# A change to a kernel

A Trainium2 kernel in raw Bass. Each change is traced through the code before it is run; then its result is given, and at the end why.

## The inputs

From the reference program:

~~~python
kernel_name = 'mk_cond_resid_d2_seqx_r4_ea204d'
_drawn_inputs = setup_inputs
def setup_inputs(seed: int=0):
    np.random.seed(seed)
    _w = jnp.asarray
    def _rec_inputs():
        import jax
        import jax.numpy as jnp
        _rk = jax.random.key(seed)
        x = -0.000125 + 0.9999 * jax.random.normal(jax.random.fold_in(_rk, 1), (16, 256, 512), jnp.float32)
        _lenS = 256 - jax.random.randint(jax.random.fold_in(_rk, 7), (16,), 0, max(1, 256 // 4) + 1, jnp.int32)
        _lenS2 = 256 - jax.random.randint(jax.random.fold_in(_rk, 8), (16,), 0, max(1, 256 // 4) + 1, jnp.int32)
        cond_2048 = 0.000782532 + 0.100527 * jax.random.normal(jax.random.fold_in(_rk, 11), (16, 512), jnp.float32)
        return (x, cond_2048)
    x, cond_2048 = _rec_inputs()
    def _L0_cond_setup():
        import jax, jax.numpy as jnp
        import numpy as np
        key = jax.random.key(seed)
        k1, k2 = jax.random.split(key)
        B, T, C, K = (4, 1024, 512, 4)
        x = jax.random.normal(k1, (B, T, C), dtype=jnp.float32)
        w = jax.random.normal(k2, (K, 1, C), dtype=jnp.float32) * 0.1
        return {'x': x, 'w': w}
    _L0_cond_all = _L0_cond_setup()
    _L0_cond_in = {k: v for k, v in _L0_cond_all.items() if k in ()}
    del _L0_cond_all
    def _L1_cond_setup():
        import jax, jax.numpy as jnp
        import numpy as np
        B, T, D = (16, 128, 512)
        key = jax.random.key(seed)
        k0, k1, k2, k3 = jax.random.split(key, 4)
        scale = 1.0 / np.sqrt(D)
        return {'initial_state': jax.random.normal(k0, (B, D), jnp.float32), 'inputs': jax.random.normal(k1, (B, T, D), jnp.float32), 'W_ih': jax.random.normal(k2, (D, 3 * D), jnp.float32) * scale, 'W_hh': jax.random.normal(k3, (D, 3 * D), jnp.float32) * scale, 'b_ih': jnp.zeros((3 * D,), jnp.float32), 'b_hh': jnp.zeros((3 * D,), jnp.float32)}
    _L1_cond_all = _L1_cond_setup()
    _L1_cond_in = {k: v for k, v in _L1_cond_all.items() if k in ('W_ih', 'W_hh', 'b_ih', 'b_hh')}
    del _L1_cond_all
    return {'x': x, 'cond_2048': cond_2048, 'L1_cond_W_ih': _L1_cond_in['W_ih'], 'L1_cond_W_hh': _L1_cond_in['W_hh'], 'L1_cond_b_ih': _L1_cond_in['b_ih'], 'L1_cond_b_hh': _L1_cond_in['b_hh']}
def setup_inputs(seed=0):
    import zlib
    import numpy as np
    out = dict(_drawn_inputs(seed))
    spreads = {'L1_cond_b_ih': (0.0, 0.1), 'L1_cond_b_hh': (0.0, 0.1)}
    factors = {}
    for name, (base, spread) in spreads.items():
        noise = np.random.default_rng([zlib.crc32(name.encode()), seed]).standard_normal(out[name].shape)
        drawn = base * np.exp(spread * noise) if base else spread * noise
        out[name] = jnp.asarray(drawn.astype(out[name].dtype))
    for name, factor in factors.items():
        out[name] = (out[name] * factor).astype(out[name].dtype)
    return out
~~~

## The kernel

This version passes the check below. Parts that the changes do not touch are left out, as marked.

~~~python
import concourse.bass as bass
from concourse import mybir
from contextlib import ExitStack
F32 = mybir.dt.float32
BF16 = mybir.dt.bfloat16
ALU = mybir.AluOpType
ACT = mybir.ActivationFunctionType
P = 128
J, C, D = 4, 4, 32
B, T, F = 16, 256, 512
K = 16
CB = C * B
H = 2
CH = C // H
HB = CH * B
G = 2 * CH
TB = 16
NB = T // TB
BANDED = range(1, C)
NQ = P // G
W2 = 2 * TB
LONG = [(a, min(a + W2, T)) for a in range(W2 + TB, T, W2)]
KEEP = 144
LAP = K - 1 + W2
QT = 4
NT = TB // QT
TAPS = 3 * K
FEW = 4
WARM = 6
LATE = 22
IDLE = {0: 2, 1: 3}
AHEAD = {0: 3}
M2 = T // 2
RZ, IN, END = CH * D, 3 * CH * D, 4 * CH * D
Q = 3
FAST = 4
M0 = 2 * FAST
LAST = T // 4 - 1
FORM = (1, 13)
STORES = [(n * TB, (n + 1) * TB) for n in range(NB - 1)] + [(T - 16, T - 8), (T - 8, T - 2), (T - 2, T - 1)]
def build(nc, x, cond, w_ih, w_hh, b_ih, b_hh, out):
    assert J * D == P
    ctx = ExitStack()
    with ctx:
        def sb(name, shape, dt=F32):
            return ctx.enter_context(nc.sbuf_tensor(name, shape, dt))
        def pb(name, n=512):
            return ctx.enter_context(nc.psum_tensor(name, [P, n], F32))
        def sem(name):
            return ctx.enter_context(nc.semaphore(name))
        def halves(name):
            return [sem(f"{name}{f}") for f in range(H)]
        x1 = sb("x1", [P, C, KEEP * B])
        xs = sb("xs", [P, C, TB * B])
        xw = {c: sb(f"xw{c}", [P, NQ, 2, B]) for c in BANDED}
        tz = {c: sb(f"tz{c}", [P, NQ, G * K]) for c in BANDED}
# ... lines 57 to 59 left out
        wih = sb("wih", [P, C, 3 * C, P])
# ... lines 61 to 65 left out
        bc = sb("bc", [P, H, END])
        pre = sb("pre", [P, B])
        zeros = sb("zeros", [P, 512], BF16)
        wt = sb("wt", [P, 4, CH, 6, P])
        sx = sb("sx", [P, 2, 4, CH, 2 * B])
        base = sb("base", [P, END + IN])
        delta = sb("delta", [P, IN])
        e27 = sb("e27", [P, 2, IN])
        e4 = sb("e4", [P, IN])
        q21 = sb("q21", [P, END])
        q12 = sb("q12", [P, END])
        q22 = sb("q22", [P, END])
# ... lines 78 to 84 left out
        pg = [[pb(f"pg{q}{f}") for f in range(H)] for q in range(Q)]
        pcv = [pb(f"pcv{q}") for q in range(2)]
        scratch = nc.dram_tensor("taps", (P, C, TAPS), F32)
# ... lines 88 to 95 left out
        s_early = sem("s_early")
# ... lines 97 to 110 left out
        s_c3 = sem("s_c3")
        s_ev = sem("s_ev")
        s_long = sem("s_long")
        s_cv = sem("s_cv")
        s_x1 = sem("s_x1")
        s_seed = halves("s_seed")
        s_gi = halves("s_gi")
        s_tin = halves("s_tin")
        s_gh = halves("s_gh")
        s_trz = halves("s_trz")
        s_tn = halves("s_tn")
# ... lines 122 to 127 left out
        s_prep = sem("s_prep")
        s_wt = sem("s_wt")
        s_sx = sem("s_sx")
        s_open = sem("s_open")
        s_base = sem("s_base")
        s_p1 = sem("s_p1")
        s_p67 = sem("s_p67")
        s_p5 = sem("s_p5")
        s_e27 = sem("s_e27")
        s_e4 = sem("s_e4")
        s_q21 = sem("s_q21")
        s_q12 = sem("s_q12")
        s_q22 = sem("s_q22")
        s_o = sem("s_o")
# ... lines 142 to 148 left out
        def chunks(a):
            return a.rearrange("p (c b) -> p c b", b=B)
        def x1_of(c, a, b):
            return x1[:, c, a % KEEP * B:(a % KEEP + b - a) * B]
        def window(k):
            return xb[k % 2]
        def products(t):
            ahead = [(2 * H + f) * C + c for c in AHEAD.values() for f in range(H)]
            return [q for q in range(2 * H * C + C * t, 2 * H * C + C * (t + 1)) if q < H * C * M0 and q not in ahead]
        total, stage = pcv
        def inputs(t):
            return range(t + 2, min(t + 3, T))
        def share(total, steps, t):
            a, b = steps
            return range(total * min(max(t - a, 0), b - a) // (b - a), total * min(max(t + 1 - a, 0), b - a) // (b - a))
        ROUNDS = {1: 4, 2: 6, 3: 9}
        TURNED = {1: 5, 2: 7, 3: 10}
        EARLY = {1: 2, 2: 2, 3: 2, 4: 3, 6: 3, 8: 2, 9: 2}
        SPANS = [(a - W2 - 4, a - 4) for a, _ in LONG]
        BAND = {1: 0, 2: 2, 3: 4}
        WINDOWS = {1: (1, 3), 2: (3, 5), 3: (5, 7)}
        PIECES = 4
        FIRST = [(lag, c) for lag in range(FEW) for c in range(C - 1)]
        REST = [(lag, c) for lag in range(K) for c in range(C - 1)]
        EVERY = [(lag, c) for c in range(C) for lag in range(K)]
        LEFT, RIGHT, WHOLE = 0, 1, 2
        LONGS = 3 * W2
        def arriving(k, c):
            at = SPANS[k][0] + W2 // C * c
            return (at - 3, at - 1) if k == c == 0 else (at - 6, at - 2)
        def convolved(t, chunks=C):
            k = sum(a <= t for a, _ in LONG) - 1
            return LONGS * k + LONGS // C * chunks
        def block_of(m, c):
            return x1_of(slice(CH * c, CH * (c + 1)), 2 * m, 2 * m + 2)
        def ready(g):
            return FAST <= g <= LAST
        @block.sync
        def _(sp):
            def band(c, g):
                if c == BANDED[0] and g == 0:
                    sp.wait_ge(s_scr, 16)
                    sp.wait_ge(s_band, len(BANDED))
                sp.dma_start(tz[c][W2 * g:W2 * (g + 1), :, g * K:(g + 1) * K],
                             bass.AP(scratch, (g * C + c) * TAPS, [[1, W2], [G * C * TAPS, NQ], [1, K]])
                             ).then_inc(s_tz[c], 16)
# ... lines 195 to 254 left out
        def _(pool):
# ... lines 256 to 264 left out
            pool.tensor_scalar(cpad[:, :, 2 * K - 1:2 * K], cpad[:, :, 2 * K - 1:2 * K], 1.0, None,
                               ALU.add).then_inc(s_cp, 1)
            pool.memset(an[:, :, :, :], 0.0).then_inc(s_zero, 1)
            pool.memset(rz[:, :, :, :, :], 0.0).then_inc(s_zero, 1)
# ... lines 269 to 271 left out
            for c in BANDED:
                pool.memset(tz[c][:, :, :], 0.0).then_inc(s_band, 1)
            pool.wait_ge(s_first, len(FIRST) + len(REST))
            pool.memset(base[:, END:], 0.0).then_inc(s_prep, 1)
            pool.tensor_copy(base[:, 0:END], bc[:, 0, :]).then_inc(s_prep, 1)
            pool.tensor_copy(q21[:, 0:RZ], bc[:, 0, 0:RZ]).then_inc(s_prep, 1)
            pool.tensor_copy(q12[:, 0:RZ], bc[:, 1, 0:RZ]).then_inc(s_prep, 1)
            pool.tensor_copy(q22[:, 0:RZ], bc[:, 1, 0:RZ]).then_inc(s_prep, 1)
            pool.tensor_tensor(delta[:, :], bc[:, 1, RZ:END], bc[:, 0, RZ:END], ALU.subtract).then_inc(s_prep, 1)
            def add_out(t):
                for f in range(H):
                    pool.wait_ge(s_h[f], t + 2)
                o = x1_of(slice(None), t, t + 1)
                pool.tensor_tensor(o, o, h_of(t, slice(None)), ALU.add).then_inc(s_o, 1)
            def weights(n):
                i, g = divmod(n, 3)
                if i >= 2:
                    pool.wait_ge(s_wt, 3 * (i - 2) + g + 1 if i == 2 else 3 * 2 + g + 1)
                def part(c, f):
                    return wih[:, CH * c:CH * (c + 1), C * g + CH * f:C * g + CH * (f + 1), :]
                def form(i):
                    return wt[:, i, :, CH * g:CH * (g + 1), :]
                a, b = [(part(0, 1), part(0, 0)), (part(1, 1), part(0, 1)),
                        (part(1, 1), form(0)), (part(1, 0), form(2))][i]
                pool.tensor_tensor(form(i), a, b, ALU.subtract).then_inc(s_wt, 1)
            def mixed(g, i):
                n = 4 * (g - FAST)
                into = sx[:, g % 2]
                if i == 0:
                    if 4 * g >= LONG[0][0]:
                        pool.wait_ge(s_long, convolved(4 * g, CH))
                    else:
                        pool.wait_ge(s_early, K)
                        pool.wait_ge(s_x1, NT)
                    pool.tensor_tensor(into[:, 2], block_of(2 * g, 0), block_of(2 * g + 1, 0),
                                       ALU.subtract).then_inc(s_sx, 1)
                elif i == 1:
                    if 4 * g >= LONG[0][0]:
                        pool.wait_ge(s_long, convolved(4 * g))
                    else:
                        pool.wait_ge(s_x1, NT * len(BANDED))
                    pool.tensor_tensor(into[:, 0], block_of(2 * g + 1, 0), block_of(2 * g + 1, 1),
                                       ALU.add).then_inc(s_sx, 1)
                elif i == 2:
                    pool.wait_ge(s_sx, n + 2)
                    pool.tensor_tensor(into[:, 1], into[:, 0], block_of(2 * g, 0), ALU.subtract).then_inc(s_sx, 1)
                elif i == 3:
                    pool.wait_ge(s_sx, n + 3)
                    pool.tensor_tensor(into[:, 3], block_of(2 * g, 1), into[:, 1], ALU.subtract).then_inc(s_sx, 1)
            def between(t):
                pool.wait_ge(s_h[1], t + 1)
                r, g = t % 4, t // 4 + 1
                if r == 3 and ready(g + 1):
                    mixed(g + 1, 0)
                n = g - FAST + 1
                if r == 0 and ready(g):
                    mixed(g, 1)
                    mixed(g, 2)
                elif r == 1 and ready(g):
                    mixed(g, 3)
                    pool.wait_ge(s_e27, n)
                    pool.tensor_tensor(q21[:, RZ:END], e27[:, 0, :], e27[:, 1, :], ALU.add).then_inc(s_q21, 1)
                elif r == 2 and ready(g):
                    pool.wait_ge(s_e4, n)
                    pool.tensor_tensor(q12[:, RZ:END], e4[:, :], delta[:, :], ALU.add).then_inc(s_q12, 1)
                    pool.wait_ge(s_q12, n)
                    pool.tensor_tensor(q22[:, RZ:END], q12[:, RZ:END], e27[:, 1, :], ALU.add).then_inc(s_q22, 1)
                if FORM[0] <= t < FORM[1]:
                    if t == FORM[0]:
                        for c in range(C):
                            pool.wait_ge(s_wih[c], 16)
                    weights(t - FORM[0])
            for t in range(T):
                if t:
                    between(t)
                for f in range(H):
# ... lines 348 to 358 left out
        def _(pe):
            def product(q):
                m, f, c = q // (H * C), q // C % H, q % C
                if m < 2 and f == 0:
                    pe.wait_ge(s_wih[c], 16)
                if m < 2 and c < C - 1:
                    pe.wait_ge(s_first, len(FIRST))
                if c == (C - 1 if m == 2 else 0):
                    pe.wait_ge(s_seed[f], m + 1)
                if FEW <= 2 * m and c == 0:
                    pe.wait_ge(s_first, len(FIRST) + len(REST))
                for j in range(J):
                    i = pe.matmul(pg[m % Q][f][D * j:D * (j + 1), RZ:END], x1_of(c, 2 * m, 2 * m + 2),
                                  wih[:, c, :, :].rearrange("p (g k) (j d) -> p j g k d", g=3, j=J)
                                  [:, j, :, f * CH:(f + 1) * CH],
                                  start=False, stop=True, skip_group_check=True)
                if c == (C - 2 if m == 2 else C - 1):
                    i.then_inc(s_gi[f], 1)
            def p1(g):
                pe.wait_ge(s_base, g - FAST + 1)
                if 4 * g >= LONG[0][0]:
                    pe.wait_ge(s_long, convolved(4 * g, CH))
                else:
                    pe.wait_ge(s_x1, NT)
                    pe.wait_ge(s_early, K)
                for c in range(CH):
                    i = times(stage, RZ, x1_of(c, 4 * g, 4 * g + 2), c, 0)
                i.then_inc(s_p1, 1)
            def times(out, at, left, c, f, part=slice(0, CH)):
                for j in range(J):
                    i = pe.matmul(out[D * j:D * (j + 1), at:at + IN].rearrange("p (g k d) -> p g k d", g=3, d=D)[:, :, part, :],
                                  left,
                                  wih[:, c, :, :].rearrange("p (g f k) (j d) -> p j f g k d", g=3, f=H, j=J)
                                  [:, j, f, :, part, :],
                                  start=False, stop=True, skip_group_check=True)
                return i
            def times_formed(out, at, left, n, c, part=slice(0, CH)):
                for j in range(J):
                    i = pe.matmul(out[D * j:D * (j + 1), at:at + IN].rearrange("p (g k d) -> p g k d", g=3, d=D)[:, :, part, :],
                                  left,
                                  wt[:, n, c, :, :].rearrange("p (g k) (j d) -> p j g k d", g=3, j=J)
                                  [:, j, :, part, :],
                                  start=False, stop=True, skip_group_check=True)
                return i
            def p2(g, c, part):
                pe.wait_ge(s_seed[0], 2 * g + 1)
                return times(pg[2 * g % Q][0], RZ, x1_of(CH + c, 4 * g, 4 * g + 2), CH + c, 0, part)
            def p3(g):
                pe.wait_ge(s_seed[1], 2 * g + 1)
                pe.wait_ge(s_sx, 4 * (g - FAST) + 4)
                for c in range(CH):
                    i = times(pg[2 * g % Q][1], RZ, sx[:, g % 2, 3, c, :], CH + c, 1)
                i.then_inc(s_gi[1], 1)
            def p4(g, c, part):
                pe.wait_ge(s_seed[0], 2 * g + 2)
                if g == FAST:
                    pe.wait_ge(s_wt, 12)
                return times_formed(pg[(2 * g + 1) % Q][0], RZ, x1_of(CH + c, 4 * g + 2, 4 * g + 4), 3, c, part)
            def p5(g):
                pe.wait_ge(s_e27, g - FAST + 1)
                for c in range(CH):
                    i = times_formed(stage, RZ, sx[:, g % 2, 0, c, :], 0, c)
                i.then_inc(s_p5, 1)
            def p6(g):
                pe.wait_ge(s_sx, 4 * (g - FAST) + 3)
                for c in range(CH):
                    i = times_formed(stage, RZ, sx[:, g % 2, 1, c, :], 2, c)
                i.then_inc(s_p67, 1)
            def p7(g, c):
                pe.wait_ge(s_base, g - FAST + 1)
                pe.wait_ge(s_sx, 4 * (g - FAST) + 1)
                return times_formed(stage, END, sx[:, g % 2, 2, c, :], 1, c)
            ALL, FRONT, BACK = slice(0, CH), slice(0, 1), slice(1, CH)
            def group(t):
                r, g = t % 4, t // 4 + 1
                if r == 0 and ready(g):
                    pe.wait_ge(s_seed[0], 2 * g + 1)
                    p7(g, 1)
                    p6(g)
                    p2(g, 0, FRONT)
                if r == 1 and ready(g):
                    p5(g)
                    p2(g, 0, BACK)
                    p2(g, 1, ALL).then_inc(s_gi[0], 1)
                if r == 2 and ready(g):
                    p4(g, 0, ALL)
                    p4(g, 1, FRONT)
                    p3(g)
                if r == 3 and ready(g):
                    p4(g, 1, BACK).then_inc(s_gi[0], 1)
                if r == 3 and ready(g + 1):
                    p7(g + 1, 0)
                    p1(g + 1)
            def recur(t, f, c):
                for j in range(J):
                    i = pe.matmul(pg[t // 2 % Q][f][D * j:D * (j + 1), 0:IN],
                                  hp[:, t % 2, 2 * c + 1 - t % 2:2 * c + 3 - t % 2, :, 1].rearrange("p u b -> p (u b)"),
                                  whh[:, c, 0:3 * F].rearrange("p (g j f n) -> p j f g n", g=3, j=J, f=H)[:, j, f],
                                  start=False, stop=True, skip_group_check=True)
                return i
# ... lines 459 to 525 left out
            for t in range(1, T):
                m = t // 2
                pe.wait_ge(s_h[0], t + 1)
                recur(t, 0, 0)
                recur(t, 0, 1)
                if t % 2 == 0:
                    pe.wait_ge(s_tin[1], m + 1)
                recur(t, 1, 0)
                pe.wait_ge(s_h[1], t + 1)
                recur(t, 0, 2)
                recur(t, 0, 3).then_inc(s_gh[0], 1)
                recur(t, 1, 1)
                recur(t, 1, 2)
                recur(t, 1, 3).then_inc(s_gh[1], 1)
                if t % 2:
                    pe.wait_ge(s_tin[0], min(m + 2, M2))
                for c in range(C):
                    for q in products(t)[c:c + 1]:
                        product(q)
# ... lines 545 to 548 left out
                if t == 4 * FAST - 6:
                    pe.wait_ge(s_early, K)
                    pe.matmul(stage[:, :], zeros[:, 0:P], zeros[:, :], start=True, stop=True).then_inc(s_open, 1)
                if t == 4 * FAST - 5:
                    pe.wait_ge(s_wt, 9)
                group(t)
        @block.scalar
        def _(act):
            def seed(m, f):
# ... lines 558 to 560 left out
                else:
                    act.wait_ge(s_tn[f], 2 * (m - Q) + 2)
                act.activation(pg[m % Q][f][:, 0:END], bc[:, f, :], ACT.Copy).then_inc(s_seed[f], 1)
            def fill(m, f, source):
                act.wait_ge(s_tn[f], 2 * (m - Q) + 2)
                act.activation(pg[m % Q][f][:, 0:END], source, ACT.Copy).then_inc(s_seed[f], 1)
            def staged(t):
                r, g = t % 4, t // 4 + 1
                n = g - FAST + 1
                if r == 0 and ready(g):
                    act.wait_ge(s_p1, n)
                    fill(2 * g, 0, stage[:, 0:END])
                if r == 0 and ready(g - 1):
                    act.wait_ge(s_q22, n - 1)
                    fill(2 * g - 1, 1, q22[:, :])
                if r == 1 and ready(g):
                    act.wait_ge(s_p67, n)
                    act.activation(e27[:, :, :].rearrange("p s n -> p (s n)"), stage[:, RZ:END + IN],
                                   ACT.Copy).then_inc(s_e27, 1)
                if r == 2 and ready(g):
                    act.wait_ge(s_p5, n)
                    act.activation(e4[:, :], stage[:, RZ:END], ACT.Copy).then_inc(s_e4, 1)
                    act.wait_ge(s_q21, n)
                    fill(2 * g + 1, 0, q21[:, :])
                    act.wait_ge(s_q12, n)
                    fill(2 * g, 1, q12[:, :])
                if r == 3 and ready(g + 1):
                    if g + 1 == FAST:
                        act.wait_ge(s_open, 1)
                        act.wait_ge(s_prep, 6)
                    act.activation(stage[:, 0:END + IN], base[:, :], ACT.Copy).then_inc(s_base, 1)
            act.dma_start(bih[:, :], b_ih).then_inc(s_small, 16)
            act.dma_start(bhh[:, :], b_hh).then_inc(s_small, 16)
            act.wait_ge(s_cp, 3)
# ... lines 595 to 597 left out
            for lag in range(K):
                act.activation(diagonal(lag), eye[:, :], ACT.Copy, scale=cnd[:, C - 1, K - 1 - lag:K - lag]).then_inc(s_dg, 1)
            for m in range(Q):
                for f in range(H):
# ... lines 602 to 624 left out
        def _(dve):
# ... lines 626 to 659 left out
            def tapped(t):
                return [(k, t - at) for k, (at, to) in enumerate(SPANS) if at <= t < to]
# ... lines 662 to 680 left out
            def transpose_in(m, f):
                if f == 0 or m < M0:
                    dve.wait_ge(s_gi[f], m + 1)
                elif m % 2 == 0:
                    dve.wait_ge(s_gi[f], M0 + (m - M0) // 2 + 1)
                else:
                    dve.wait_ge(s_seed[f], m + 1)
                dve.transpose(gn[:, m % 2, :, f, :, :, 1].rearrange("p u c b -> p c u b"),
                              pg[m % Q][f][:, IN:END]).then_inc(s_tin[f], 1)
            def transpose_rz(t, f):
                dve.wait_ge(s_gh[f], t + 1)
                dve.transpose(gt[:, f, :, :].rearrange("p c r -> p (c r)"),
                              pg[t // 2 % Q][f][:, RZ:IN]).then_inc(s_trz[f], 1)
            def transpose_n(t, f):
                dve.transpose(gn[:, t // 2 % 2, :, f, :, :, 0].rearrange("p u c b -> p c u b"),
                              pg[t // 2 % Q][f][:, 0:RZ]).then_inc(s_tn[f], 1)
            def scan_n(t, f):
                dve.wait_ge(s_rz[f], t + 1)
                dve.wait_ge(s_tn[f], t + 1)
                dve.wait_ge(s_tin[f], t // 2 + 1)
                dve.tensor_tensor_scan(an[:, f].rearrange("p n s -> p (n s)"),
                                       rz[:, f, 0].rearrange("p n s -> p (n s)"),
                                       gn[:, t // 2 % 2, t % 2, f].rearrange("p c b s -> p (c b s)"),
                                       0.0, ALU.mult, ALU.add).then_inc(s_an[f], 1)
            def scan_h(t, f):
                dve.wait_ge(s_n[f], t + 1)
                dve.wait_ge(s_zh[f], t + 1)
                dve.wait_ge(s_zc[f], t + 1)
                if t > 1:
                    dve.wait_ge(s_o, t - 1)
                a, n = 2 * f * CH + 1, 2 * CH - 1
                dve.tensor_tensor_scan(hp[:, (t + 1) % 2, a:a + n].rearrange("p c b s -> p (c b s)"),
                                       zcp[:, f, 0:n].rearrange("p c b s -> p (c b s)"),
                                       nzh[:, f, 0:n].rearrange("p c b s -> p (c b s)"),
                                       0.0, ALU.mult, ALU.add).then_inc(s_h[f], 1)
# ... lines 716 to 744 left out
            for t in range(T):
# ... lines 746 to 748 left out
                    transpose_in(i // H, i % H)
                scan_n(t, 0)
                transpose_rz(t, 1)
                transpose_n(t, 1)
                scan_h(t, 0)
                scan_n(t, 1)
                for k, i in tapped(t):
                    long(k, i, LEFT)
# ... lines 757 to 771 left out
def kernel(x, cond_2048, L1_cond_W_ih, L1_cond_W_hh, L1_cond_b_ih, L1_cond_b_hh):
# ... lines 773 to 789 left out
    args = [nc.dram_tensor(n, a.shape, F32, kind="ExternalInput").ap() for n, a in arrays.items()]
    out = nc.dram_tensor("out", (P, C, T * B), F32, kind="ExternalOutput").ap()
# ... lines 792 to 796 left out
~~~

## The check

Each version is built for the chip and then run in the instruction-level simulator with its race detector on. The run must end, and the outputs must be finite and agree with the reference within bounds. A version can fail by a data race, a semaphore race, a deadlock, NaN or inf, wrong values, a read of memory that it has not written, or a refusal by the build. The simulator fills memory that was never written with NaN and refuses most reads of bytes that still belong to an earlier tile. The race detector takes semaphore waits and drains, with what follows from them, as order. Queue order serves between TensorE's matmuls and transposes, except in the row-tile case below; on another engine it does not order a compute instruction's write after an earlier compute instruction's read, whatever the distance. It also counts as data races, when nothing orders them, two engines on one PSUM bank and 32-partition quadrant, reads included; two matmuls from different row tiles of one tiling mode into one bank and quadrant; and two Pool instructions in which different Q7 cores both read or both write the same 16 partitions, the cores being counted from each operand's start partition. A wait on an engine's compute instruction covers its earlier compute instructions. Most reads of SBUF or PSUM bytes last written under another tensor's name are refused, padding included.

## Change 1, to the kernel above

~~~diff
--- before.py
+++ after.py
@@ -37,6 +37,9 @@
 M0 = 2 * FAST
 LAST = T // 4 - 1
 FORM = (1, 13)
+DEEP = 10
+DEEP_FORM = [13, 15, 16, 17, 19, 20, 21, 23]
+HALF = IN // 2
 STORES = [(n * TB, (n + 1) * TB) for n in range(NB - 1)] + [(T - 16, T - 8), (T - 8, T - 2), (T - 2, T - 1)]
 def build(nc, x, cond, w_ih, w_hh, b_ih, b_hh, out):
     assert J * D == P
@@ -67,11 +70,20 @@
         pre = sb("pre", [P, B])
         zeros = sb("zeros", [P, 512], BF16)
         wt = sb("wt", [P, 4, CH, 6, P])
-        sx = sb("sx", [P, 2, 4, CH, 2 * B])
-        base = sb("base", [P, END + IN])
-        delta = sb("delta", [P, IN])
-        e27 = sb("e27", [P, 2, IN])
-        e4 = sb("e4", [P, IN])
+        sx = tz[BANDED[0]][:, :, :].rearrange("p q n -> p (q n)")[:, 4 * 3 * P:].rearrange("p (s i c n) -> p s i c n", s=2, i=4, c=CH)
+        flat = xs[:, :, :].rearrange("p c n -> p (c n)")
+        base = flat[:, 0:END + IN]
+        delta = flat[:, END + IN:END + 2 * IN]
+        jb = flat[:, END + 2 * IN:END + 4 * IN].rearrange("p (k n) -> p k n", k=2)
+        lt = [tz[c][:, :, :].rearrange("p q n -> p (q n)")[:, 0:4 * 3 * P].rearrange("p (n g x) -> p n g x", n=4, x=P)
+              for c in BANDED[:2]]
+        spare = tz[BANDED[2]][:, :, :].rearrange("p q n -> p (q n)")
+        ev = spare[:, 0:4 * IN].rearrange("p (s n) -> p s n", s=2)
+        s3 = spare[:, 4 * IN:6 * IN].rearrange("p (k q c n) -> p k q c n", k=3, q=2, c=CH)
+        sl = spare[:, 6 * IN:6 * IN + 4 * P].rearrange("p (k s i n) -> p k s i n", k=2, s=2, i=4)
+        sd = sb("sd", [P, 2, 2 * (END + IN) + 2 * P])
+        jd = sb("jd", [P, 2, HALF])
+        e7 = tz[BANDED[1]][:, :, :].rearrange("p q n -> p (q n)")[:, 4 * 3 * P:4 * 3 * P + IN]
         q21 = sb("q21", [P, END])
         q12 = sb("q12", [P, END])
         q22 = sb("q22", [P, END])
@@ -135,6 +147,13 @@
         s_p5 = sem("s_p5")
         s_e27 = sem("s_e27")
         s_e4 = sem("s_e4")
+        s_e7 = sem("s_e7")
+        s_front = sem("s_front")
+        s_back = sem("s_back")
+        s_lt = sem("s_lt")
+        s_s3 = sem("s_s3")
+        s_sl = sem("s_sl")
+        s_d = sem("s_d")
         s_q21 = sem("s_q21")
         s_q12 = sem("s_q12")
         s_q22 = sem("s_q22")
@@ -157,7 +176,7 @@
             return [q for q in range(2 * H * C + C * t, 2 * H * C + C * (t + 1)) if q < H * C * M0 and q not in ahead]
         total, stage = pcv
         def inputs(t):
-            return range(t + 2, min(t + 3, T))
+            return range(t + 1, min(t + 3, T)) if t % 2 else range(0)
         def share(total, steps, t):
             a, b = steps
             return range(total * min(max(t - a, 0), b - a) // (b - a), total * min(max(t + 1 - a, 0), b - a) // (b - a))
@@ -183,6 +202,33 @@
             return x1_of(slice(CH * c, CH * (c + 1)), 2 * m, 2 * m + 2)
         def ready(g):
             return FAST <= g <= LAST
+        def deep(g):
+            return DEEP <= g <= LAST
+        def job(g):
+            return DEEP - 3 <= g <= LAST - 3
+        def jobs(g):
+            return g - (DEEP - 3) + 1
+        def pair_of(g):
+            return (0, g + 3) if g % 2 else (1, g + 2)
+        def formed(g, i):
+            before = 4 * (min(g, DEEP) - FAST) + 3 * max(g - DEEP, 0)
+            return before + {3: 1, 1: 2, 2: 3, 4: 4}[i] - (1 if deep(g) else 0)
+        def raw(kind, g, grp, c):
+            if kind:
+                return s3[:, g // 2 % 3, grp, c, :]
+            return x1_of(c, 4 * (g + grp), 4 * (g + grp) + 2)
+        def column_half(a, k):
+            return a.rearrange("p (g k d) -> p g k d", g=3, d=D)[:, :, k, :]
+        def seed_of(g):
+            return sd[:, g // 2 % 2, g % 2 * (END + IN):(g % 2 + 1) * (END + IN)]
+        def seed_part(kind, g, k):
+            return column_half(seed_of(g)[:, RZ + kind * IN:RZ + (kind + 1) * IN], k)
+        def seed_pair(kind, g):
+            at, step = RZ + kind * IN + D, END + IN - D
+            both = sd[:, g // 2 % 2, at:at + 2 * step].rearrange("p (s y) -> p s y", y=step)[:, :, 0:IN]
+            return both.rearrange("p s (g k d) -> p s g k d", g=3, d=D)[:, :, :, 0, :]
+        def threes(a):
+            return a.rearrange("p (g d) -> p g d", d=D)
         @block.sync
         def _(sp):
             def band(c, g):
@@ -272,12 +318,21 @@
             for c in BANDED:
                 pool.memset(tz[c][:, :, :], 0.0).then_inc(s_band, 1)
             pool.wait_ge(s_first, len(FIRST) + len(REST))
+            pool.wait_ge(s_c3, 1)
             pool.memset(base[:, END:], 0.0).then_inc(s_prep, 1)
             pool.tensor_copy(base[:, 0:END], bc[:, 0, :]).then_inc(s_prep, 1)
+            pool.memset(jb[:, :, :], 0.0).then_inc(s_prep, 1)
+            pool.memset(jd[:, :, :], 0.0).then_inc(s_prep, 1)
             pool.tensor_copy(q21[:, 0:RZ], bc[:, 0, 0:RZ]).then_inc(s_prep, 1)
             pool.tensor_copy(q12[:, 0:RZ], bc[:, 1, 0:RZ]).then_inc(s_prep, 1)
             pool.tensor_copy(q22[:, 0:RZ], bc[:, 1, 0:RZ]).then_inc(s_prep, 1)
             pool.tensor_tensor(delta[:, :], bc[:, 1, RZ:END], bc[:, 0, RZ:END], ALU.subtract).then_inc(s_prep, 1)
+            pool.wait_ge(s_prep, 4)
+            pool.tensor_copy(threes(jb[:, 0, 0:HALF]), column_half(bc[:, 0, RZ:END], 0)).then_inc(s_prep, 1)
+            pool.tensor_tensor(threes(jd[:, 0, :]), column_half(bc[:, 0, RZ:END], 1), column_half(bc[:, 0, RZ:END], 0),
+                               ALU.subtract).then_inc(s_prep, 1)
+            for g in range(4):
+                pool.tensor_copy(seed_of(g)[:, 0:RZ], bc[:, 0, 0:RZ]).then_inc(s_prep, 1)
             def add_out(t):
                 for f in range(H):
                     pool.wait_ge(s_h[f], t + 2)
@@ -294,15 +349,29 @@
                 a, b = [(part(0, 1), part(0, 0)), (part(1, 1), part(0, 1)),
                         (part(1, 1), form(0)), (part(1, 0), form(2))][i]
                 pool.tensor_tensor(form(i), a, b, ALU.subtract).then_inc(s_wt, 1)
+            def deep_weights(n):
+                kind, i = n // 4, [1, 0, 2, 3][n % 4]
+                def part(c, k):
+                    if kind:
+                        return wt[:, 1, c, :, :].rearrange("p (g k) n -> p g k n", k=CH)[:, :, k, :]
+                    return wih[:, c, :, :].rearrange("p (g f k) n -> p f g k n", g=3, f=H)[:, 0, :, k, :]
+                def form(i):
+                    return lt[kind][:, i]
+                if i >= 2:
+                    pool.wait_ge(s_lt, n)
+                a, b = [(part(0, 1), part(0, 0)), (part(1, 1), part(0, 1)),
+                        (part(1, 1), form(0)), (part(1, 0), form(2))][i]
+                pool.tensor_tensor(form(i), a, b, ALU.subtract).then_inc(s_lt, 1)
+            def front_chunks_ready(g):
+                if 4 * g >= LONG[0][0]:
+                    pool.wait_ge(s_long, convolved(4 * g, CH))
+                else:
+                    pool.wait_ge(s_early, K)
+                    pool.wait_ge(s_x1, NT)
             def mixed(g, i):
-                n = 4 * (g - FAST)
                 into = sx[:, g % 2]
-                if i == 0:
-                    if 4 * g >= LONG[0][0]:
-                        pool.wait_ge(s_long, convolved(4 * g, CH))
-                    else:
-                        pool.wait_ge(s_early, K)
-                        pool.wait_ge(s_x1, NT)
+                if i == 3:
+                    front_chunks_ready(g)
                     pool.tensor_tensor(into[:, 2], block_of(2 * g, 0), block_of(2 * g + 1, 0),
                                        ALU.subtract).then_inc(s_sx, 1)
                 elif i == 1:
@@ -313,34 +382,91 @@
                     pool.tensor_tensor(into[:, 0], block_of(2 * g + 1, 0), block_of(2 * g + 1, 1),
                                        ALU.add).then_inc(s_sx, 1)
                 elif i == 2:
-                    pool.wait_ge(s_sx, n + 2)
+                    pool.wait_ge(s_sx, formed(g, 1))
                     pool.tensor_tensor(into[:, 1], into[:, 0], block_of(2 * g, 0), ALU.subtract).then_inc(s_sx, 1)
+                elif i == 4:
+                    pool.wait_ge(s_sx, formed(g, 2))
+                    pool.tensor_tensor(into[:, 3], block_of(2 * g, 1), into[:, 1], ALU.subtract).then_inc(s_sx, 1)
+            def differences(g):
+                front_chunks_ready(g)
+                two = x1[:, 0:CH, 4 * g % KEEP * B:(4 * g % KEEP + 8) * B].rearrange("p c (q i n) -> p q c i n", q=2, i=2)
+                pool.tensor_tensor(s3[:, g // 2 % 3], two[:, :, :, 0, :], two[:, :, :, 1, :],
+                                   ALU.subtract).then_inc(s_s3, 1)
+            def deep_mixed(at, i):
+                kind, g = pair_of(at)
+                into, n = sl[:, kind, g // 2 % 2], 4 * (jobs(at) - 1)
+                if i == 1:
+                    if kind:
+                        pool.wait_ge(s_s3, (g - DEEP) // 2 + 1)
+                    else:
+                        front_chunks_ready(g)
+                    pool.tensor_tensor(into[:, 0], raw(kind, g, 1, 0), raw(kind, g, 1, 1), ALU.add).then_inc(s_sl, 1)
+                elif i == 2:
+                    pool.wait_ge(s_sl, n + 1)
+                    pool.tensor_tensor(into[:, 1], into[:, 0], raw(kind, g, 0, 0), ALU.subtract).then_inc(s_sl, 1)
                 elif i == 3:
-                    pool.wait_ge(s_sx, n + 3)
-                    pool.tensor_tensor(into[:, 3], block_of(2 * g, 1), into[:, 1], ALU.subtract).then_inc(s_sx, 1)
+                    pool.tensor_tensor(into[:, 2], raw(kind, g, 0, 0), raw(kind, g, 1, 0), ALU.subtract).then_inc(s_sl, 1)
+                elif i == 4:
+                    pool.wait_ge(s_sl, n + 2)
+                    pool.tensor_tensor(into[:, 3], raw(kind, g, 0, 1), into[:, 1], ALU.subtract).then_inc(s_sl, 1)
+            def seeds(at):
+                kind, g = pair_of(at)
+                n = 3 * (jobs(at) - 1)
+                pool.wait_ge(s_e4, at - FAST + 1)
+                pool.tensor_copy(seed_part(kind, g, 0), threes(ev[:, 1, IN:IN + HALF])).then_inc(s_d, 1)
+                pool.tensor_tensor(seed_pair(kind, g),
+                                   ev[:, :, IN + HALF:].rearrange("p s (g d) -> p s g d", d=D),
+                                   threes(ev[:, 0, IN:IN + HALF]).unsqueeze(1).to_broadcast([P, 2, 3, D]),
+                                   ALU.add).then_inc(s_d, 1)
+                pool.wait_ge(s_d, n + 2)
+                pool.tensor_tensor(seed_part(kind, g + 1, 1), seed_part(kind, g + 1, 0), threes(ev[:, 0, IN + HALF:]),
+                                   ALU.add).then_inc(s_d, 1)
             def between(t):
                 pool.wait_ge(s_h[1], t + 1)
                 r, g = t % 4, t // 4 + 1
-                if r == 3 and ready(g + 1):
-                    mixed(g + 1, 0)
                 n = g - FAST + 1
-                if r == 0 and ready(g):
-                    mixed(g, 1)
-                    mixed(g, 2)
-                elif r == 1 and ready(g):
-                    mixed(g, 3)
-                    pool.wait_ge(s_e27, n)
-                    pool.tensor_tensor(q21[:, RZ:END], e27[:, 0, :], e27[:, 1, :], ALU.add).then_inc(s_q21, 1)
-                elif r == 2 and ready(g):
-                    pool.wait_ge(s_e4, n)
-                    pool.tensor_tensor(q12[:, RZ:END], e4[:, :], delta[:, :], ALU.add).then_inc(s_q12, 1)
-                    pool.wait_ge(s_q12, n)
-                    pool.tensor_tensor(q22[:, RZ:END], q12[:, RZ:END], e27[:, 1, :], ALU.add).then_inc(s_q22, 1)
+                seven = e7[:, :] if job(g) else ev[:, 1, IN:]
+                if r == 0:
+                    if ready(g):
+                        mixed(g, 1)
+                        mixed(g, 2)
+                    if job(g + 1):
+                        deep_mixed(g + 1, 1)
+                        deep_mixed(g + 1, 2)
+                elif r == 1:
+                    if ready(g):
+                        mixed(g, 4)
+                        pool.wait_ge(s_e27, n)
+                        if job(g):
+                            pool.wait_ge(s_e7, jobs(g))
+                        pool.tensor_tensor(q21[:, RZ:END], ev[:, 1, 0:IN], seven, ALU.add).then_inc(s_q21, 1)
+                    if job(g + 1):
+                        deep_mixed(g + 1, 3)
+                elif r == 2:
+                    if ready(g):
+                        pool.wait_ge(s_e4, n)
+                        pool.tensor_tensor(q12[:, RZ:END], ev[:, 0, 0:IN], delta[:, :], ALU.add).then_inc(s_q12, 1)
+                        pool.wait_ge(s_q12, n)
+                        pool.tensor_tensor(q22[:, RZ:END], q12[:, RZ:END], seven, ALU.add).then_inc(s_q22, 1)
+                    if job(g + 2) and pair_of(g + 2)[0]:
+                        differences(pair_of(g + 2)[1])
+                else:
+                    if job(g):
+                        seeds(g)
+                    if ready(g + 1) and not deep(g + 1):
+                        mixed(g + 1, 3)
+                    if job(g + 1):
+                        deep_mixed(g + 1, 4)
                 if FORM[0] <= t < FORM[1]:
                     if t == FORM[0]:
                         for c in range(C):
                             pool.wait_ge(s_wih[c], 16)
                     weights(t - FORM[0])
+                if t in DEEP_FORM:
+                    if t == DEEP_FORM[0]:
+                        pool.wait_ge(s_wt, 12)
+                        pool.wait_ge(s_cv, len(BANDED))
+                    deep_weights(DEEP_FORM.index(t))
             for t in range(T):
                 if t:
                     between(t)
@@ -374,16 +500,6 @@
                                   start=False, stop=True, skip_group_check=True)
                 if c == (C - 2 if m == 2 else C - 1):
                     i.then_inc(s_gi[f], 1)
-            def p1(g):
-                pe.wait_ge(s_base, g - FAST + 1)
-                if 4 * g >= LONG[0][0]:
-                    pe.wait_ge(s_long, convolved(4 * g, CH))
-                else:
-                    pe.wait_ge(s_x1, NT)
-                    pe.wait_ge(s_early, K)
-                for c in range(CH):
-                    i = times(stage, RZ, x1_of(c, 4 * g, 4 * g + 2), c, 0)
-                i.then_inc(s_p1, 1)
             def times(out, at, left, c, f, part=slice(0, CH)):
                 for j in range(J):
                     i = pe.matmul(out[D * j:D * (j + 1), at:at + IN].rearrange("p (g k d) -> p g k d", g=3, d=D)[:, :, part, :],
@@ -400,55 +516,148 @@
                                   [:, j, :, part, :],
                                   start=False, stop=True, skip_group_check=True)
                 return i
-            def p2(g, c, part):
-                pe.wait_ge(s_seed[0], 2 * g + 1)
-                return times(pg[2 * g % Q][0], RZ, x1_of(CH + c, 4 * g, 4 * g + 2), CH + c, 0, part)
+            def times_deep(columns, left, kind, n):
+                for j in range(J):
+                    i = pe.matmul(columns(stage[D * j:D * (j + 1), :]), left,
+                                  lt[kind][:, n].rearrange("p g (j d) -> p j g d", j=J)[:, j],
+                                  start=False, stop=True, skip_group_check=True)
+                return i
+            def times_raw(columns, left, kind, c, k):
+                for j in range(J):
+                    w = (wt[:, 1, c, :, :].rearrange("p (g k) (j d) -> p j g k d", g=3, j=J)[:, j, :, k, :] if kind else
+                         wih[:, c, :, :].rearrange("p (g f k) (j d) -> p j f g k d", g=3, f=H, j=J)[:, j, 0, :, k, :])
+                    i = pe.matmul(columns(stage[D * j:D * (j + 1), :]), left, w,
+                                  start=False, stop=True, skip_group_check=True)
+                return i
+            def shared_first(a):
+                return threes(a[:, END:END + HALF])
+            def shared_second(a):
+                return threes(a[:, END + HALF:END + IN])
+            def own(kind, k):
+                at = END if kind else RZ
+                return lambda a: column_half(a[:, at:at + IN], k)
+            def front_of_pair(at):
+                kind, g = pair_of(at)
+                pe.wait_ge(s_sl, 4 * (jobs(at) - 1) + 3)
+                times_raw(shared_first, raw(kind, g, 0, 0), kind, 0, 0)
+                return times_deep(shared_second, sl[:, kind, g // 2 % 2, 2, :], kind, 1)
+            def back_of_pair(at):
+                kind, g = pair_of(at)
+                times_deep(shared_first, sl[:, kind, g // 2 % 2, 1, :], kind, 2)
+                return times_deep(shared_second, sl[:, kind, g // 2 % 2, 0, :], kind, 0)
+            def own_parts(g, kind):
+                first = g - g % 2
+                if g % 2 == 0:
+                    pe.wait_ge(s_sl, 4 * jobs(first - 3 + kind))
+                    times_raw(own(kind, 0), raw(kind, first, 0, 1), kind, 1, 0)
+                    return times_raw(own(kind, 1), sl[:, kind, first // 2 % 2, 3, :], kind, 1, 1)
+                return times_deep(own(kind, 0), raw(kind, first, 1, 1), kind, 3)
+            def p1(g):
+                if deep(g):
+                    return own_parts(g, 0)
+                pe.wait_ge(s_x1, NT)
+                pe.wait_ge(s_early, K)
+                for c in range(CH):
+                    i = times(stage, RZ, x1_of(c, 4 * g, 4 * g + 2), c, 0)
+                return i
+            def p2(g, pieces):
+                for c, k in pieces:
+                    i = times(pg[2 * g % Q][0], RZ, x1_of(CH + c, 4 * g, 4 * g + 2), CH + c, 0, k)
+                return i
             def p3(g):
                 pe.wait_ge(s_seed[1], 2 * g + 1)
-                pe.wait_ge(s_sx, 4 * (g - FAST) + 4)
+                pe.wait_ge(s_sx, formed(g, 4))
                 for c in range(CH):
                     i = times(pg[2 * g % Q][1], RZ, sx[:, g % 2, 3, c, :], CH + c, 1)
                 i.then_inc(s_gi[1], 1)
-            def p4(g, c, part):
+            def p4(g, pieces):
                 pe.wait_ge(s_seed[0], 2 * g + 2)
                 if g == FAST:
                     pe.wait_ge(s_wt, 12)
-                return times_formed(pg[(2 * g + 1) % Q][0], RZ, x1_of(CH + c, 4 * g + 2, 4 * g + 4), 3, c, part)
+                for c, k in pieces:
+                    i = times_formed(pg[(2 * g + 1) % Q][0], RZ, x1_of(CH + c, 4 * g + 2, 4 * g + 4), 3, c, k)
+                return i
             def p5(g):
                 pe.wait_ge(s_e27, g - FAST + 1)
                 for c in range(CH):
                     i = times_formed(stage, RZ, sx[:, g % 2, 0, c, :], 0, c)
-                i.then_inc(s_p5, 1)
+                return i
             def p6(g):
-                pe.wait_ge(s_sx, 4 * (g - FAST) + 3)
+                pe.wait_ge(s_seed[0], 2 * g + 1)
+                pe.wait_ge(s_sx, formed(g, 2))
                 for c in range(CH):
                     i = times_formed(stage, RZ, sx[:, g % 2, 1, c, :], 2, c)
-                i.then_inc(s_p67, 1)
+                return i
             def p7(g, c):
-                pe.wait_ge(s_base, g - FAST + 1)
-                pe.wait_ge(s_sx, 4 * (g - FAST) + 1)
+                pe.wait_ge(s_sx, formed(g, 3))
                 return times_formed(stage, END, sx[:, g % 2, 2, c, :], 1, c)
             ALL, FRONT, BACK = slice(0, CH), slice(0, 1), slice(1, CH)
+            WHOLE_PRODUCT = [(0, FRONT), (0, BACK), (1, FRONT), (1, BACK)]
+            def second(g):
+                if not job(g):
+                    return (1, 4, 4) if not deep(g) else (2, 4, 4)
+                return (1, 2, 4) if g % 2 else (0, 1, 4)
+            def fourth(g):
+                if not job(g):
+                    return (3, 4) if not deep(g) else (2, 4)
+                return (0, 3) if g % 2 else (0, 4)
+            def run(pieces, a, b):
+                if a == 0 and b == 4:
+                    return [(0, ALL), (1, ALL)]
+                return pieces[a:b]
+            def second_part(g, r):
+                at = (0,) + second(g)
+                if at[r + 1] > at[r]:
+                    i = p2(g, run(WHOLE_PRODUCT, at[r], at[r + 1]))
+                    if at[r + 1] == 4:
+                        i.then_inc(s_gi[0], 1)
+            def fourth_part(g, r):
+                at = (0,) + fourth(g) + (4,)
+                if at[r - 1] > at[r - 2]:
+                    i = p4(g, run(WHOLE_PRODUCT, at[r - 2], at[r - 1]))
+                    if at[r - 1] == 4:
+                        i.then_inc(s_gi[0], 1)
             def group(t):
                 r, g = t % 4, t // 4 + 1
-                if r == 0 and ready(g):
-                    pe.wait_ge(s_seed[0], 2 * g + 1)
-                    p7(g, 1)
-                    p6(g)
-                    p2(g, 0, FRONT)
-                if r == 1 and ready(g):
-                    p5(g)
-                    p2(g, 0, BACK)
-                    p2(g, 1, ALL).then_inc(s_gi[0], 1)
-                if r == 2 and ready(g):
-                    p4(g, 0, ALL)
-                    p4(g, 1, FRONT)
+                if r == 0:
+                    if ready(g):
+                        if not job(g) and not deep(g):
+                            pe.wait_ge(s_seed[0], 2 * g + 1)
+                            p7(g, 1)
+                        if job(g):
+                            pe.wait_ge(s_front, jobs(g))
+                        i = p6(g)
+                        if job(g):
+                            i = front_of_pair(g)
+                        i.then_inc(s_p67, 1)
+                    if ready(g - 1):
+                        fourth_part(g - 1, 4)
+                    if ready(g):
+                        second_part(g, 0)
+                elif r == 1 and ready(g):
+                    if job(g):
+                        pe.wait_ge(s_back, jobs(g))
+                    i = p5(g)
+                    if job(g):
+                        i = back_of_pair(g)
+                    i.then_inc(s_p5, 1)
+                    second_part(g, 1)
+                elif r == 2 and ready(g):
                     p3(g)
-                if r == 3 and ready(g):
-                    p4(g, 1, BACK).then_inc(s_gi[0], 1)
-                if r == 3 and ready(g + 1):
-                    p7(g + 1, 0)
-                    p1(g + 1)
+                    second_part(g, 2)
+                    fourth_part(g, 2)
+                elif r == 3:
+                    if ready(g + 1):
+                        pe.wait_ge(s_base, g + 1 - FAST + 1)
+                        if deep(g + 1):
+                            own_parts(g + 1, 1)
+                        else:
+                            p7(g + 1, 0)
+                            if job(g + 1):
+                                p7(g + 1, 1)
+                        p1(g + 1).then_inc(s_p1, 1)
+                    if ready(g):
+                        fourth_part(g, 3)
             def recur(t, f, c):
                 for j in range(J):
                     i = pe.matmul(pg[t // 2 % Q][f][D * j:D * (j + 1), 0:IN],
@@ -526,6 +735,8 @@
             for t in range(1, T):
                 m = t // 2
                 pe.wait_ge(s_h[0], t + 1)
+                if t % 2 == 0:
+                    pe.wait_ge(s_tin[0], m + 1)
                 recur(t, 0, 0)
                 recur(t, 0, 1)
                 if t % 2 == 0:
@@ -537,8 +748,6 @@
                 recur(t, 1, 1)
                 recur(t, 1, 2)
                 recur(t, 1, 3).then_inc(s_gh[1], 1)
-                if t % 2:
-                    pe.wait_ge(s_tin[0], min(m + 2, M2))
                 for c in range(C):
                     for q in products(t)[c:c + 1]:
                         product(q)
@@ -551,6 +760,8 @@
                     pe.matmul(stage[:, :], zeros[:, 0:P], zeros[:, :], start=True, stop=True).then_inc(s_open, 1)
                 if t == 4 * FAST - 5:
                     pe.wait_ge(s_wt, 9)
+                if t == 4 * (DEEP - 3) - 4:
+                    pe.wait_ge(s_lt, 8)
                 group(t)
         @block.scalar
         def _(act):
@@ -570,16 +781,28 @@
                 if r == 0 and ready(g):
                     act.wait_ge(s_p1, n)
                     fill(2 * g, 0, stage[:, 0:END])
+                    if job(g):
+                        if ready(g - 1):
+                            act.wait_ge(s_q22, n - 1)
+                        act.activation(e7[:, :], stage[:, END:END + IN], ACT.Copy).then_inc(s_e7, 1)
                 if r == 0 and ready(g - 1):
                     act.wait_ge(s_q22, n - 1)
                     fill(2 * g - 1, 1, q22[:, :])
+                if r == 0 and job(g):
+                    act.wait_ge(s_e7, jobs(g))
+                    act.activation(stage[:, END:END + IN], jb[:, pair_of(g)[0], :], ACT.Copy).then_inc(s_front, 1)
                 if r == 1 and ready(g):
                     act.wait_ge(s_p67, n)
-                    act.activation(e27[:, :, :].rearrange("p s n -> p (s n)"), stage[:, RZ:END + IN],
-                                   ACT.Copy).then_inc(s_e27, 1)
+                    if job(g - 1):
+                        act.wait_ge(s_d, 3 * jobs(g - 1))
+                    act.activation(ev[:, 1, :], stage[:, RZ:END + IN], ACT.Copy).then_inc(s_e27, 1)
+                    if job(g):
+                        act.wait_ge(s_e27, n)
+                        act.activation(stage[:, END + HALF:END + IN], jd[:, pair_of(g)[0], :], ACT.Copy).then_inc(s_back, 1)
                 if r == 2 and ready(g):
                     act.wait_ge(s_p5, n)
-                    act.activation(e4[:, :], stage[:, RZ:END], ACT.Copy).then_inc(s_e4, 1)
+                    n2 = 2 * IN if job(g) else IN
+                    act.activation(ev[:, 0, 0:n2], stage[:, RZ:RZ + n2], ACT.Copy).then_inc(s_e4, 1)
                     act.wait_ge(s_q21, n)
                     fill(2 * g + 1, 0, q21[:, :])
                     act.wait_ge(s_q12, n)
@@ -587,8 +810,11 @@
                 if r == 3 and ready(g + 1):
                     if g + 1 == FAST:
                         act.wait_ge(s_open, 1)
-                        act.wait_ge(s_prep, 6)
-                    act.activation(stage[:, 0:END + IN], base[:, :], ACT.Copy).then_inc(s_base, 1)
+                        act.wait_ge(s_prep, 14)
+                    if deep(g + 1):
+                        act.wait_ge(s_d, 3 * jobs((g + 1) // 2 * 2 - 2))
+                    act.activation(stage[:, 0:END + IN], seed_of(g + 1) if deep(g + 1) else base[:, :],
+                                   ACT.Copy).then_inc(s_base, 1)
             act.dma_start(bih[:, :], b_ih).then_inc(s_small, 16)
             act.dma_start(bhh[:, :], b_hh).then_inc(s_small, 16)
             act.wait_ge(s_cp, 3)
@@ -749,8 +975,8 @@
                     transpose_in(i // H, i % H)
                 scan_n(t, 0)
                 transpose_rz(t, 1)
+                scan_h(t, 0)
                 transpose_n(t, 1)
-                scan_h(t, 0)
                 scan_n(t, 1)
                 for k, i in tapped(t):
                     long(k, i, LEFT)
~~~

### Trace

1. Hunks in order.
 - Constants: DEEP=10, DEEP_FORM, HALF=96.
 - Buffers: `sx`, `lt`, `ev`, `s3`, `sl`, `e7` become views of `tz`; `base`, `delta`, `jb` become views of `xs`; `sd` and `jd` are new.
 - Seven new semaphores. `inputs(t)` now returns two indices on odd t and none on even t. Helper functions are added.
 - Pool: `s_c3` wait, larger prep, `deep_weights`, `deep_mixed`, `differences`, `seeds`.
 - PE: `p1`..`p7` and `group` rewritten. The `s_tin[0]` wait moves from the end of odd t to the front of even t. An `s_lt` wait is added.
 - ACT: `staged` gains `e7`, `jb` and `jd` traffic through the `stage` bank.
 - DVE: `transpose_n(t, 1)` moves from before `scan_h(t, 0)` to after it.

2. View sizes. RZ=64, IN=192, END=256. Each `tz` row has 32*64 = 2048 floats. `lt` takes 1536, `sx` the last 512 (2*4*2*32). `e7` is 1536..1728 of `tz[2]`. `spare` holds `ev` 0..768, `s3` 768..1152, `sl` 1152..1664. `xs` has 1024: base 448, delta 192, jb 384, which is exact. `sd` is 1152 wide, and `seed_pair` for kind 1 ends at 288+832 = 1120. All views fit.

3. Are the old contents of `tz` still in use? The first `sx` write is `mixed(4,3)` at t=11, behind `s_early` and `pool.wait_ge(s_x1, NT)`, which follows chunk 1's evacuation; `sx` is in chunk 1's `tz`. `mixed(4,1)` waits for `NT * len(BANDED)`, and `deep_weights` waits `s_cv` at t=13. ACT's first `ev` write follows `s_p67`, a PE signal that covers earlier PE work. The `xs` readers are in left-out lines; `s_first` and the added `s_c3` are the printed guards.

4. Prep counts. Eight increments come before `pool.wait_ge(s_prep, 4)`, which covers the `jb` and `jd` memsets; then come two and four more. The total is 14, which matches `act.wait_ge(s_prep, 14)`.

5. `s_sx` counts. For g=4..9 the order is 3,1,2,4, giving offsets 1..4. For g≥10 it is 1,2,4, and `formed` subtracts one: 1,2,3. `s_sl` at job 7 (t=20,20,21,23) gives 1..4; `front_of_pair(7)` at t=24 waits for 3. `own_parts(10,1)` at t=35 waits for 4*jobs(8) = 8, reached at t=31. The last is pair 62, from jobs 59 and 60. All agree.

6. Does a wait for convolved input stall Pool? `deep_mixed(9,1)` at t=28 reads group 12 (times 48..55) and waits `convolved(48, CH)` = 48. `SPANS[0]` is (12,44). At three increments per step, 16 steps end at DVE's t=27. Pool's t=28 already follows DVE's `scan_h(27,1)`, and nothing printed in DVE's step 27 needs Pool's step 28. The body of `long` is left out.

7. `stage` bank, middle trip g=11. ACT fills from `stage`, copies `e7`, waits `s_e7`, writes `jb` and signals `s_front`; PE waits for it before `p6`. ACT copies `ev[:,1]`, waits `s_e27`, writes `jd` and signals `s_back`; PE waits for it before `p5`. The base write at r=3 follows the wait on `s_q12`, which follows `s_e4`. No engine pair overlaps in this bank. `ev` reuse is held by `s_d` and `s_q22`, `e7` reuse by `s_q22`.

8. Values. `ev[1,192:288]` is P1, `ev[1,288:]` is P7, `ev[0,192:288]` is P1+P6, `ev[0,288:]` is P5 plus the bias difference. `seeds` forms P1, P1+P6+P5, P1+P6+P7, and the last plus P5; `own_parts` adds P2, P3 and the fourth product, whose `lt` form already has the negative sign. This is the same seven-product scheme as the main one. `sd` slot reuse at job 11 waits `s_e4` of g=11, behind ACT's read of seed 11 at t=39.

9. Product deadlines. `fourth_part(g, 4)` at t=4g precedes DVE's `transpose_in(2g+1,0)` at t=4g+1. The last, g=63, issues at t=252 for DVE's t=253. `s_gi[0]` order stays second, then fourth.

10. Moved `s_tin[0]` wait. For even t it stands before `recur(t, 0, 0)` with m+1; at t=2 it needs 2, and DVE's `inputs(1)` = {2,3} supplies it. `recur(t, 1, 0)` at even t still has its `s_tin[1]` wait. The bank is therefore free of `transpose_in` reads.

11. DVE reorder. `transpose_n(t, 1)` reads `pg[t // 2 % Q][f][:, 0:RZ]` with f=1. What holds the next PE writer of that bank? At step t+1 PE runs `pe.wait_ge(s_h[0], t + 1)` with its own t, then `recur(t, 0, 0)`, `recur(t, 0, 1)`, `recur(t, 1, 0)`, and only then `pe.wait_ge(s_h[1], t + 1)`. With odd PE t no `s_tin` wait stands between.

12. Numbers for DVE t=2, PE t=3. Both use m=1, bank `pg[1][1]`. PE waits `s_h[0]`≥4, raised by `scan_h(2,0)`: the steps' values start at 2, as `add_out(t)` waiting for t+2 shows. Before the change DVE issued `transpose_n(2,1)` ahead of `scan_h(2,0)`, so this wait covered it. Now the order is `transpose_rz(2,1)`, `scan_h(2,0)`, `transpose_n(2,1)`. PE may write columns 0:192 with `recur(3,1,0)` while DVE still reads columns 0:64.

13. Could another signal order them? Printed PE code has no wait on `s_tn`. `s_h[1]`, which would cover the transpose, is awaited after `recur(3,1,0)`. `scan_h(2,0)` waits on `s_n[0]`, `s_zh[0]`, `s_zc[0]` and `s_o`, all upstream of the moved transpose. The `group`, `product` and ACT fill waits reached before PE's t=3 concern other banks or earlier steps. The same pair arises at PE t=1 on `pg[0][1]`, and at every odd t. The question stays open in the code: nothing closes it.

14. Effect. The overlap in bytes (0:64 inside 0:192) is a read against an accumulating write. The Trainium skill's PSUM page also says that a TensorE write and a VectorE read on one bank and quadrant at once is a collision, and that hardware does not arbitrate.

15. Weighing. The new pair arithmetic, counts and buffer reuse trace as consistent. The fault lies in the DVE reorder: it removed the only order between `transpose_n(t,1)` and `recur(t+1,1,0)` for even t. It is met in the first steps on every schedule, since no wait connects the two. The forecast is a data race on a `pg` bank of half 1.

Verdict before the run: it fails with a data race (chance of passing: 4 in 100).

### Result

The version failed with a data race.

~~~text
PsumBankConflict: PSUM bank conflict (core 0): PE WRITE(pg01) and the earlier DVE READ(pg01) both use PSUM bank 1, partitions 0-31, and nothing orders them: the earlier instruction is DVE instruction #78 and engine PE is only synchronized with DVE instructions through #77.
Prior Instruction I-23899 : DVE StreamTranspose out=[dt.float32@gn_set+64:[[512, 128], [32, 2], [128, 2], [2, 16]]] in=[dt.float32@pg01_set:[[512, 128], [1, 64]]]  update:S[s_tn1]++1
Current Instruction I-4996 :  PE Matmult out=[dt.float32@pg01_set:[[512, 32], [1, 192]]] in=[dt.float32@whh_set+64:[[8192, 128], [512, 3], [1, 64]], dt.float32@hp_set+289:[[576, 128], [2, 32]]] start_tensor_calc=False stop_tensor_calc=True tile_size=(128, 32) tile_position=(0, 0) 
~~~

## Trying a fix

Steps 11 to 13 found this fault. Bank `pg01` is `pg[0][1]`: PE's write is `recur(1, 1, 0)`. DVE #78 is `transpose_n(0, 1)`, now after `scan_h(0, 0)`, #77. Odd steps need `s_tn[1]` to reach `t`; waiting on PE preserves the reorder.

~~~diff
--- before.py
+++ after.py
@@ -742,4 +742,6 @@
                 if t % 2 == 0:
                     pe.wait_ge(s_tin[1], m + 1)
+                else:
+                    pe.wait_ge(s_tn[1], t)
                 recur(t, 1, 0)
                 pe.wait_ge(s_h[1], t + 1)
~~~

`transpose_n(t - 1, 1)` raises `s_tn[1]` to `t`, so the odd-step write follows that read. Even steps use another bank, guarded by its fill. The transpose needs only DVE work upstream of this PE step, so no cycle arises; the next increment follows `s_gh[1]`, after the wait. The main risk is a second fault hidden in the large pair scheduling or in left-out lines, though the printed counts agree. Chance of passing: 87 in 100.

The patched version passed the check.

The pass confirms that the race is gone, though the version was not run on a chip. The wait cures the fault and adds order only at odd steps; it gives up just the overlap of the transpose with `recur(t, 1, 0)`. `pg[0][1]` also serves t=6 and 7, but the message bears out `transpose_n(0, 1)`: its output `gn_set+64`, in a row of 512, lies in the half of `gn` for even `t // 2`, where t=6 and 7 would write at 320. DVE #78 is too early for t=12, as each step needs at least seven DVE instructions. No hunk was tested alone, so none is proven by itself.

## Why change 1 failed

The deciding rule, stated by the check and the message: a wait on an engine's compute instruction covers its earlier compute instructions, not its later ones, and two engines on one PSUM bank and quadrant need order. Before the change the transpose stood ahead of `scan_h(t, 0)`, so the `s_h[0]` wait covered it.

The race could do harm on a chip: the accumulating write also covers the columns being read, and the Trainium skill's PSUM page calls such a meeting a collision.

The trace in hindsight. The forecast was right. Steps 11 to 13 decided it, naming the pair, the missing wait and the late `s_h[1]` wait; step 13 also named PE t=1 on `pg[0][1]`, which fits the message better than step 12's example.

Step 5 is false in one number: for `own_parts(10,1)` it says 8 is "reached at t=31". `deep_mixed(8,4)` runs at r=3 with g+1=8, so g=7 and t=27; the wait at t=35 still closes.

Step 9 is false where it says that the last, g=63, issues at t=252. `job(63)` is false, so `fourth(63)` is (2, 4): that product ends at r=3, t=251, and `fourth_part(63, 4)` issues nothing. Only odd job groups issue at t=4g, the last being g=59 at t=236. The deadline still holds.

Step 6 is loose in its times: 48..55 is the pair of groups 12 and 13, and `deep_mixed(9, 1)` itself reads only times 52 and 53. The wait it names is right. Step 1 overlooks one odd step: `inputs(255)` is empty.

Step 6 rested on the left-out body of `long`, step 3 partly on left-out `xs` readers. The patched version keeps the lines behind both, so its pass settles those doubts for the simulator.

To carry over. When an access is moved behind the instruction whose semaphore another engine awaits, check each conflicting access of that engine for order that still holds, directly or through other waits. In PSUM any access by another engine to the same bank and quadrant conflicts, reads included. Where the waits or banks differ between steps, as at odd and even steps here, check each kind separately.
